# Edge pass: reordered per-group schedule on TensorE, ScalarE and VectorE, with the slot sums of x issued one group ahead

A Trainium2 kernel in raw Bass, reviewed for correctness before it was run.

## The reference

~~~python
import numpy as np
import jax
import jax.numpy as jnp
def _softmax(x, axis=-1):
    return jax.nn.softmax(x, axis=axis)
def _gelu(x):
    return jax.nn.gelu(x, approximate=True)
def _silu(x):
    return jax.nn.silu(x)
def _sigmoid(x):
    return jax.nn.sigmoid(x)
def _layernorm(x, axis=-1, eps=1e-05):
    m = jnp.mean(x, axis=axis, keepdims=True)
    v = jnp.var(x, axis=axis, keepdims=True)
    return (x - m) / jnp.sqrt(v + eps)
def _scatter_add(tgt, idx, src, axis=0):
    return tgt.at[idx].add(src)
def _segment_sum(src, seg, n):
    return jax.ops.segment_sum(src, seg, n)
kernel_name = 'mk_gnn_resnorm_d1_gnn_r32_dfb0d1'
def setup_inputs(seed: int=0):
    np.random.seed(seed)
    _w = jnp.asarray
    def _rec_inputs():
        import jax
        import jax.numpy as jnp
        _gk = jax.random.key(seed)
        x = 0.0001712 + 1 * jax.random.normal(jax.random.fold_in(_gk, 1), (3125, 16), jnp.float32)
        src = jax.random.randint(jax.random.fold_in(_gk, 2), (100000,), 0, 3125, jnp.int32)
        dst = jax.random.randint(jax.random.fold_in(_gk, 3), (100000,), 0, 3125, jnp.int32)
        _o = jnp.argsort(dst, stable=True)
        src = src[_o]
        dst = dst[_o]
        edge_attr_6 = jax.random.uniform(jax.random.fold_in(_gk, 11), (100000, 6), jnp.float32, 0.0, 1)
        return (x, src, dst, edge_attr_6)
    x, src, dst, edge_attr_6 = _rec_inputs()
    def _L0_gnn_setup():
        import jax, jax.numpy as jnp
        import numpy as np
        LATENT = 16
        KDIM = 128
        EDIM = 6
        DEPTH = 4
        N_NODES = 50000
        N_EDGES = 25000
        def _kernel_net(edge_attr, kW1, kb1, kW2, kb2, kW3, kb3):
            h = jax.nn.gelu(edge_attr @ kW1 + kb1)
            h = jax.nn.gelu(h @ kW2 + kb2)
            return h @ kW3 + kb3
        key = jax.random.key(seed)
        ks = jax.random.split(key, 12)
        inp = {'nodes': jax.random.normal(ks[0], (N_NODES, LATENT), dtype=jnp.float32), 'edge_index': jax.random.randint(ks[1], (2, N_EDGES), 0, N_NODES, dtype=jnp.int64), 'edge_attr': jax.random.uniform(ks[2], (N_EDGES, EDIM), dtype=jnp.float32), 'kW1': jax.random.normal(ks[3], (EDIM, KDIM), dtype=jnp.float32) / np.sqrt(EDIM), 'kb1': jnp.zeros((KDIM,), dtype=jnp.float32), 'kW2': jax.random.normal(ks[4], (KDIM, KDIM), dtype=jnp.float32) / np.sqrt(KDIM), 'kb2': jnp.zeros((KDIM,), dtype=jnp.float32), 'kW3': jax.random.normal(ks[5], (KDIM, LATENT * LATENT), dtype=jnp.float32) / np.sqrt(KDIM), 'kb3': jnp.zeros((LATENT * LATENT,), dtype=jnp.float32), 'root_W': jax.random.normal(ks[6], (DEPTH, LATENT, LATENT), dtype=jnp.float32) / np.sqrt(LATENT), 'root_b': jnp.zeros((DEPTH, LATENT), dtype=jnp.float32)}
        return inp
    _L0_gnn_all = _L0_gnn_setup()
    _L0_gnn_in = {k: v for k, v in _L0_gnn_all.items() if k in ('kW1', 'kb1', 'kW2', 'kb2', 'kW3', 'kb3', 'root_W', 'root_b')}
    del _L0_gnn_all
    return {'x': x, 'src': src, 'dst': dst, 'edge_attr_6': edge_attr_6, 'L0_gnn_kW1': _L0_gnn_in['kW1'], 'L0_gnn_kb1': _L0_gnn_in['kb1'], 'L0_gnn_kW2': _L0_gnn_in['kW2'], 'L0_gnn_kb2': _L0_gnn_in['kb2'], 'L0_gnn_kW3': _L0_gnn_in['kW3'], 'L0_gnn_kb3': _L0_gnn_in['kb3'], 'L0_gnn_root_W': _L0_gnn_in['root_W'], 'L0_gnn_root_b': _L0_gnn_in['root_b']}
def reference(x, src, dst, edge_attr_6, L0_gnn_kW1, L0_gnn_kb1, L0_gnn_kW2, L0_gnn_kb2, L0_gnn_kW3, L0_gnn_kb3, L0_gnn_root_W, L0_gnn_root_b):
    import jax
    import jax.numpy as jnp
    def _L0_gnn_ref(nodes, edge_attr, kW1, kb1, kW2, kb2, kW3, kb3, root_W, root_b, edge_index):
        import jax, jax.numpy as jnp
        import numpy as np
        LATENT = 16
        KDIM = 128
        EDIM = 6
        DEPTH = 4
        N_NODES = 50000
        N_EDGES = 25000
        def _kernel_net(edge_attr, kW1, kb1, kW2, kb2, kW3, kb3):
            h = jax.nn.gelu(edge_attr @ kW1 + kb1)
            h = jax.nn.gelu(h @ kW2 + kb2)
            return h @ kW3 + kb3
        src, dst = (edge_index[0], edge_index[1])
        n = nodes.shape[0]
        w = _kernel_net(edge_attr, kW1, kb1, kW2, kb2, kW3, kb3).reshape(-1, LATENT, LATENT)
        deg = jax.ops.segment_sum(jnp.ones((src.shape[0],), nodes.dtype), dst, num_segments=n)
        inv_deg = jnp.where(deg > 0, 1.0 / jnp.maximum(deg, 1.0), 0.0)[:, None]
        for i in range(DEPTH):
            msg = jnp.einsum('ei,eio->eo', nodes[src], w)
            agg = jax.ops.segment_sum(msg, dst, num_segments=n)
            agg = agg * inv_deg
            nodes = jax.nn.gelu(agg + nodes @ root_W[i] + root_b[i])
        return nodes
    edge_index = jnp.stack([src, dst])
    x = _layernorm(x + _L0_gnn_ref(x, edge_attr_6, L0_gnn_kW1, L0_gnn_kb1, L0_gnn_kW2, L0_gnn_kb2, L0_gnn_kW3, L0_gnn_kb3, L0_gnn_root_W, L0_gnn_root_b, edge_index), axis=-1)
    return x
_drawn_inputs = setup_inputs
def setup_inputs(seed=0):
    import zlib
    import numpy as np
    out = dict(_drawn_inputs(seed))
    spreads = {'L0_gnn_kb1': (0.0, 0.443),
     'L0_gnn_kb2': (0.0, 0.1),
     'L0_gnn_kb3': (0.0, 0.1),
     'L0_gnn_root_b': (0.0, 0.1)}
    factors = {'edge_attr_6': 3.866}
    for name, (base, spread) in spreads.items():
        noise = np.random.default_rng([zlib.crc32(name.encode()), seed]).standard_normal(out[name].shape)
        drawn = base * np.exp(spread * noise) if base else spread * noise
        out[name] = jnp.asarray(drawn.astype(out[name].dtype))
    for name, factor in factors.items():
        out[name] = (out[name] * factor).astype(out[name].dtype)
    return out
~~~

## The kernel before

This version passed the check below.

Parts that the change does not touch are left out, as marked.

~~~python
import concourse.bass as bass
from concourse import mybir
from contextlib import ExitStack
F32 = mybir.dt.float32
BF16 = mybir.dt.bfloat16
F16 = mybir.dt.float16
I32 = mybir.dt.int32
U32 = mybir.dt.uint32
ALU = mybir.AluOpType
ACT = mybir.ActivationFunctionType
AX = mybir.AxisListType
P = 128
TG = 16
SL = 8
PART = 9
NPICK = 7
NPICK_MLP = 3
BANK_PICKS = 3
QUAD = 32
MAGIC = 1.5 * 2 ** 23
NOWHERE = 1.0e6
EPS = 1e-5
def layout(n_nodes, n_edges, lat):
    lo = -(-n_nodes // P)
    hi = n_nodes // lo
    assert hi * lo == n_nodes and (lat + 1) * lo <= 512
    tiles = -(-n_edges // (P * TG)) * TG
    return dict(LO=lo, HI=hi, NT=tiles, NG=tiles // TG, RB=-(-tiles // P),
                NC=-(-n_nodes // (PART * P)))
# ... lines 30 to 39 left out
def at_least(eng, sem, value):
    if not isinstance(value, int) or value > 0:
        eng.wait_ge(sem, value)
def gnn_kernel(nc, x, src, dst, edge_attr, kW1, kb1, kW2, kb2, kW3, kb3, root_W, root_b, consts, out):
    N, LAT = x.shape
    E, ED = edge_attr.shape
    K = kW2.shape[0]
    DEPTH = root_W.shape[0]
    d = layout(N, E, LAT)
    LO, HI, NT, NG, RB = d["LO"], d["HI"], d["NT"], d["NG"], d["RB"]
    cols, ncols = constants(N, E, LAT)
    NW = -(-N // SL)
    FULL, REST = E // P, E % P
    NL = LO * LAT
    NLD = NL + LO
    PER = TG * LAT
    CB = 8 * LAT
    NCB = -(-NL // CB)
    NC = d["NC"]
    PL = PART * LAT
    PAIRS = (NG - 5) // 2
    assert NG % 2 == 1 and NG >= 7 and K == P and TG * SL == P
    nodes_dram = nc.dram_tensor("nodes_scratch", (N, LAT), F32).ap()
    part_dram = nc.dram_tensor("src_part_scratch", (NT, P), F16).ap()
    h2_dram = nc.dram_tensor("h2_scratch", (NG * P, TG * K), F32).ap()
    ctx = ExitStack()
    with ctx:
        def sb(name, shape, dt=F32):
            return ctx.enter_context(nc.sbuf_tensor(name, shape, dt))
        def sem(name):
            return ctx.enter_context(nc.semaphore(name))
# ... lines 71 to 117 left out
        rel = sb("rel", [P, NT])
        picked = sb("picked", [P, NG, TG])
        node = sb("node", [P, NG])
        below = sb("below", [P, NG, HI])
        node_hi = sb("node_hi", [P, NG])
        node_lo = sb("node_lo", [P, NG])
        attr = [sb(f"attr{b}", [P, TG, ED]) for b in range(2)]
        attr_left = sb("attr_left", [P, 2, TG, ED])
# ... lines 126 to 157 left out
        bank = [ctx.enter_context(nc.psum_tensor(f"bank{i}", [P, 512], F32)) for i in range(8)]
# ... lines 159 to 177 left out
        attr_turned = sem("attr_turned")
        attrT_ready = sem("attrT_ready")
        mm1_done = sem("mm1_done")
        h1_ready = sem("h1_ready")
# ... lines 182 to 186 left out
        gathers_begun = sem("gathers_begun")
        gathered = [sem("gathered0"), sem("gathered1")]
        in_slot_ready = sem("in_slot_ready")
        xs_ready = sem("xs_ready")
        hi_loaded = [sem("hi_loaded0"), sem("hi_loaded1")]
        hot_src_ready = sem("hot_src_ready")
        picked_done = sem("picked_done")
        masked_ready = sem("masked_ready")
        selected = sem("selected")
        g_done = sem("g_done")
        g_copied = sem("g_copied")
# ... lines 198 to 205 left out
        agg_ready = sem("agg_ready")
        every = [s_chain, s_load, s_fill, s_rows, s_hi, s_hi_out, s_mm, s_copied, *attr_loaded, attr_split, attr_turned, attrT_ready,
                 mm1_done, h1_ready, mm2_done, h2_ready, *h2_stored, *h2_loaded,
                 ix_ready, gathers_begun, *gathered, in_slot_ready, xs_ready, *hi_loaded,
                 hot_src_ready, picked_done, masked_ready, selected, g_done, g_copied, xsum_done, xsum_masked,
                 slotT_done, slotT_copied,
                 slot_done, hot_ready, spread_ready, scattered, agg_ready]
# ... lines 213 to 219 left out
        def setup():
            block = ctx2.enter_context(nc.Block())
            @block.sync
            def _(sp):
# ... lines 224 to 246 left out
                for w, a in enumerate((src, dst)):
                    whole = FULL // P
                    if whole:
                        sp.dma_start(rows_i[:, w, 0:whole, :],
                                     a[0:whole * P * P].rearrange("(g r e) -> r g e", r=P, e=P)).then_inc(s_rows, 16)
                    more = FULL - whole * P
                    if more:
                        sp.dma_start(rows_i[0:more, w, whole, :],
                                     a[whole * P * P:FULL * P].rearrange("(r e) -> r e", e=P)).then_inc(s_rows, 16)
                    if REST:
                        sp.dma_start(rows_i[more:more + 1, w, whole, 0:REST],
                                     a[FULL * P:E].rearrange("(r e) -> r e", r=1)).then_inc(s_rows, 16)
                sp.wait_ge(s_hi, 1)
                whole, more = NT // P, NT % P
                sp.dma_start(part_dram[0:whole * P, :].rearrange("(g r) e -> r g e", r=P),
                             row_hi16[:, 0:whole, :]).then_inc(s_hi_out, 16) if whole else None
                if more:
                    sp.dma_start(part_dram[whole * P:NT, :], row_hi16[0:more, whole, :]).then_inc(s_hi_out, 16)
                sp.wait_ge(s_load, 16 * 42)
                sp.wait_ge(s_hi_out, 16 * (bool(whole) + bool(more)))
            n_rows = 16 * 2 * (bool(FULL // P) + bool(FULL % P) + bool(REST))
            @block.gpsimd
            def _(pool):
# ... lines 270 to 273 left out
                pool.memset(rows_i[:, 0, :, :], 0).then_inc(s_fill, 1)
                pool.memset(rows_i[:, 1, :, :], int(NOWHERE)).then_inc(s_fill, 1)
                pool.memset(ones[:, :], 1.0).then_inc(s_fill, 1)
                for b in range(2):
# ... lines 278 to 337 left out
            @block.tensor
            def _(pe):
                pe.wait_ge(s_fill, 7)
                pe.wait_ge(s_chain, 29 + RB)
                for r in range(RB):
                    if r >= 2:
                        pe.wait_ge(s_copied, r - 1)
                    nc.tensor.matmul(bank[r % 2][:, 0:P], ones[:, :], diag[:, r, :], start=True, stop=True)
                    nc.tensor.transpose(bank[r % 2][:, P:2 * P], rows_f[:, 0, r, :], ident)
                    nc.tensor.transpose(bank[r % 2][:, 2 * P:3 * P], rows_f[:, 1, r, :], ident).then_inc(s_mm, 1)
                nc.tensor.matmul(bank[2][:, 0:1], ones[:, :], wide_any[:, :], start=True, stop=True).then_inc(s_mm, 1)
        def windows(new_base):
            with nc.Block() as block:
                @block.vector
                def _(dve):
# ... lines 353 to 362 left out
                    link(nc.vector.tensor_tensor(picked[:, :, :], base[:, :].rearrange("p (g t) -> p g t", t=TG),
                                                 slot_tile.unsqueeze(1).to_broadcast([P, NG, TG]), ALU.mult))
                    link(nc.vector.tensor_reduce(node[:, :], picked[:, :, :], AX.X, ALU.add))
                    link(nc.vector.tensor_scalar(node[:, :], node[:, :], slot, None, ALU.add))
                    link(nc.vector.tensor_tensor(below[:, :, :], node[:, :].unsqueeze(2).to_broadcast([P, NG, HI]),
                                                 first_of_hi.unsqueeze(1).to_broadcast([P, NG, HI]), ALU.is_ge))
                    link(nc.vector.tensor_reduce(node_hi[:, :], below[:, :, :], AX.X, ALU.add))
                    link(nc.vector.tensor_scalar(node_hi[:, :], node_hi[:, :], -1.0, None, ALU.add))
# ... lines 371 to 373 left out
        def edge_pass(rows, with_mlp):
            n_pick = NPICK_MLP if with_mlp else NPICK
            ps_pick = bank[7:8] if with_mlp else bank[5:8]
            n_banks = -(-n_pick // BANK_PICKS)
            bank_tiles = [range(BANK_PICKS * j, min(BANK_PICKS * (j + 1), n_pick)) for j in range(n_banks)]
            n_dma = TG - n_pick
            block_ctx = nc.Block()
            block = block_ctx.__enter__()
            def over_groups(eng, step):
                step(0, 0, 0)
                step(1, 1, 0)
                with eng.Fori(1, 1 + PAIRS) as h:
                    step(h * 2, 0, h)
                    step(h * 2 + 1, 1, h)
                for g in range(NG - 3, NG):
                    step(g, g % 2, g // 2)
            def last_group(g):
                return isinstance(g, int) and g == NG - 1
            @block.sync
            def _(sp):
# ... lines 394 to 397 left out
                def load_hi(g, b):
                    at_least(sp, hot_src_ready, g - 1)
                    sp.dma_start(hi_all[b][:, 0:n_pick * P], part_dram[bass.ds(g * TG + n_dma, n_pick), :]
                                 .rearrange("t e -> (t e)").unsqueeze(0).to_broadcast([P, n_pick * P]))\
                      .then_inc(hi_loaded[b], 16)
                def step(g, b, half):
                    if not last_group(g):
                        load_hi(g + 1, 1 - b)
                    if not with_mlp:
                        at_least(sp, g_done, 4 * (g - 1))
                        sp.dma_start(h2[b][:, :, :].rearrange("p t k -> p (t k)"),
                                     h2_dram[bass.ds(g * P, P), :]).then_inc(h2_loaded[b], 16)
                        return
                    at_least(sp, attr_split, 5 * (g - 1))
                    if last_group(g):
                        t = FULL - g * TG
                        if t:
# ... lines 415 to 418 left out
                    else:
                        sp.dma_start(attr[b][:, :, 0:ED], edge_attr[bass.ds(g * (TG * P), TG * P), :]
                                     .rearrange("(t e) f -> e t f", e=P)).then_inc(attr_loaded[b], 16)
                    if not isinstance(g, int) or g >= 1:
                        store(g - 1, 1 - b)
                load_hi(0, 0)
                over_groups(sp, step)
                if with_mlp:
                    store(NG - 1, 0)
                    sp.wait_ge(h2_stored[0], 16 * (NG - NG // 2))
                    sp.wait_ge(h2_stored[1], 16 * (NG // 2))
            last_loads = 16 * (bool(FULL - (NG - 1) * TG) + bool(REST))
            @block.gpsimd
            def _(pool):
                def step(g, b, half):
                    at_least(pool, gathered[b], half * (16 * n_dma))
                    nc.gpsimd.tensor_copy(ix[b][:, :], src_e[:, bass.ds(g * TG, TG)]).then_inc(ix_ready, 1)
                    pool.wait_ge(ix_ready, g + 1)
                    at_least(pool, xs_ready, g - 1)
                    at_least(pool, xsum_done, g - 1)
                    pool.sem_inc(gathers_begun, 1)
                    for t in range(n_dma):
                        pool.indirect_dma_start(out=xe[b][:, t, :], out_offset=None, in_=rows,
                                                in_offset=bass.IndirectOffsetOnAxis(ap=ix[b][:, t:t + 1], axis=0))\
                            .then_inc(gathered[b], 16)
                over_groups(pool, step)
                pool.wait_ge(gathered[0], (NG - NG // 2) * 16 * n_dma)
                pool.wait_ge(gathered[1], (NG // 2) * 16 * n_dma)
            @block.scalar
            def _(act):
                def hidden1(g, n):
                    act.wait_ge(mm1_done, g * 4 + (n + 1))
                    at_least(act, mm2_done, g * 4 + (n - 1))
                    nc.scalar.activation(h1[n % 2][:, :], ps_1[:, :], ACT.Gelu_apprx_tanh,
                                         bias=b1[:, :]).then_inc(h1_ready, 1)
                def hidden2(g, n, b, half):
                    if n == 0:
                        at_least(act, g_done, 4 * (g - 1))
                        at_least(act, h2_stored[b], half * 16)
                    act.wait_ge(mm2_done, g * 4 + (n + 1))
                    nc.scalar.activation(h2[b][:, :, :].rearrange("p (m q h) k -> p m h q k", m=2, h=2)[:, n // 2, n % 2, :, :],
                                         ps_2[:, :].rearrange("p (q k) -> p q k", k=K),
                                         ACT.Gelu_apprx_tanh).then_inc(h2_ready, 1)
                def copy_g(g, b, j):
                    act.wait_ge(g_done, g * 4 + (j + 1))
                    nc.scalar.copy(g_sb[b][:, 4 * j:4 * j + 4, :, :].rearrange("k t s i -> k (t s i)"),
                                   ps_g[j % 2][:, :]).then_inc(g_copied, 1)
                def step(g, b, half):
                    more = with_mlp and not last_group(g)
                    at_least(act, slotT_done, g - 1)
                    for j in range(4):
                        copy_g(g, b, j)
                        if more:
                            hidden1(g + 1, j)
                            if j:
                                hidden2(g + 1, j - 1, 1 - b, half + b)
                    if more:
                        hidden2(g + 1, 3, 1 - b, half + b)
                    act.wait_ge(slotT_done, g + 1)
                    at_least(act, slot_done, g)
                    nc.scalar.copy(slotT[:, :], ps_slotT).then_inc(slotT_copied, 1)
                if with_mlp:
                    for n in range(5):
                        if n < 4:
                            hidden1(0, n)
                        if n:
                            hidden2(0, n - 1, 0, 0)
                over_groups(act, step)
            @block.vector
            def _(dve):
                def spread_slots(g, b):
                    at_least(dve, scattered, g - 1)
                    nc.vector.tensor_scalar(hot_hi[b][:, :], his, node_hi[:, bass.ds(g, 1)], None, ALU.is_equal)
                    at_least(dve, spread_ready, g)
                    nc.vector.tensor_scalar(hot_lo[:, :], los, node_lo[:, bass.ds(g, 1)], None,
                                            ALU.is_equal).then_inc(hot_ready, 1)
                    dve.wait_ge(slot_done, g + 1)
                    dve.wait_ge(hot_ready, g + 1)
                    nc.vector.tensor_tensor(spread[b][:, NL:NLD], hot_lo[:, :],
                                            ps_deg.to_broadcast([P, LO]), ALU.mult)
                    nc.vector.tensor_tensor(
                        spread[b][:, 0:NL].rearrange("p (l o) -> p l o", o=LAT),
                        hot_lo[:, :].unsqueeze(2).to_broadcast([P, LO, LAT]),
                        ps_slot.unsqueeze(1).to_broadcast([P, LO, LAT]), ALU.mult).then_inc(spread_ready, 1)
                def split_attr(g, b, half):
                    if last_group(g):
                        dve.wait_ge(attr_loaded[b], half * 16 + last_loads)
                    else:
                        dve.wait_ge(attr_loaded[b], half * 16 + 16)
                    at_least(dve, attr_turned, g)
                    of = attr[b][:, :, :]
                    for a in range(3):
                        here = attr_parts[:, :, 3 * ED * a:3 * ED * (a + 1)].rearrange("p t (b f) -> p t b f", f=ED)
                        nc.vector.tensor_copy(here, of.unsqueeze(2).to_broadcast([P, TG, 3, ED]))\
                            .then_inc(attr_split, 1)
                        if a < 2:
                            dve.wait_ge(attr_split, g * 5 + (2 * a + 1))
                            nc.vector.tensor_tensor(attr_left[:, a, :, :], of, here[:, :, 0, :], ALU.subtract)\
                                .then_inc(attr_split, 1)
                            dve.wait_ge(attr_split, g * 5 + (2 * a + 2))
                            of = attr_left[:, a, :, :]
                def copy_attr(g):
                    dve.wait_ge(attr_turned, g + 1)
                    at_least(dve, mm1_done, g * 4)
                    nc.vector.tensor_copy(attrT[:, :], ps_attrT).then_inc(attrT_ready, 1)
                def hot_sources(g, b, half):
                    at_least(dve, picked_done, (g - 1) * n_banks)
                    at_least(dve, selected, (g - 1) * n_banks)
                    nc.vector.tensor_tensor(
                        hot_part[b][:, 0:n_pick, :],
                        src_part[:, bass.ds(g * TG + n_dma, n_pick)].unsqueeze(2).to_broadcast([P, n_pick, PART]),
                        parts.unsqueeze(1).to_broadcast([P, n_pick, PART]), ALU.is_equal)
                    dve.wait_ge(hi_loaded[b], half * 16 + 16)
                    for c in range(NC):
                        last = nc.vector.tensor_scalar(hot_src[b][:, c, 0:n_pick * P], hi_all[b][:, 0:n_pick * P],
                                                       chunk_hi[:, c:c + 1], None, ALU.is_equal)
                    last.then_inc(hot_src_ready, 1)
                def select(g, b, half):
                    at_least(dve, xsum_done, g - 1)
                    dve.wait_ge(hot_src_ready, g + 1)
                    for j in range(n_banks):
                        n = len(bank_tiles[j])
                        t = slice(BANK_PICKS * j, BANK_PICKS * j + n)
                        dve.wait_ge(picked_done, g * n_banks + (j + 1))
                        at_least(dve, selected, (g - 1) * n_banks + (j + 1))
                        nc.vector.tensor_tensor(
                            masked[:, t, :, :],
                            ps_pick[j][:, 0:n * PL].rearrange("p (t l f) -> p t l f", t=n, l=PART),
                            hot_part[b][:, t, :].unsqueeze(3).to_broadcast([P, n, PART, LAT]), ALU.mult)\
                            .then_inc(masked_ready, 1)
                        dve.wait_ge(masked_ready, g * n_banks + (j + 1))
                        nc.vector.tensor_reduce(xe[b][:, n_dma + BANK_PICKS * j:n_dma + BANK_PICKS * j + n, :],
                                                masked[:, t, :, :].rearrange("p t l f -> p t f l"), AX.X, ALU.add)\
                            .then_inc(selected, 1)
                def slot_products(g, b, half):
                    at_least(dve, slotT_done, g - 1)
                    at_least(dve, g_done, 4 * (g - 1))
                    nc.vector.tensor_tensor(in_slot[b][:, :, :],
                                            rel[:, bass.ds(g * TG, TG)].unsqueeze(2).to_broadcast([P, TG, SL]),
                                            slots.unsqueeze(1).to_broadcast([P, TG, SL]), ALU.is_equal)\
                        .then_inc(in_slot_ready, 1)
                    dve.wait_ge(in_slot_ready, g + 1)
                    dve.wait_ge(gathered[b], half * (16 * n_dma) + 16 * n_dma)
                    dve.wait_ge(selected, (g + 1) * n_banks)
                    for q in range(4):
                        t = slice(4 * q, 4 * q + 4)
                        last = nc.vector.tensor_tensor(
                            xs[b][:, t, :, :],
                            xe[b][:, t, :].unsqueeze(2).to_broadcast([P, 4, SL, LAT]),
                            in_slot[b][:, t, :].unsqueeze(3).to_broadcast([P, 4, SL, LAT]), ALU.mult)
                    last.then_inc(xs_ready, 1)
                def mask_xsum(g):
                    at_least(dve, slotT_done, g)
                    dve.wait_ge(xsum_done, g + 1)
                    nc.vector.tensor_tensor(xsum[:, :], ps_xsum, own_tile, ALU.mult).then_inc(xsum_masked, 1)
                def step(g, b, half):
                    nxt = (g + 1, 1 - b, half + b)
                    more = not last_group(g)
                    if with_mlp and more:
                        copy_attr(g + 1)
                    mask_xsum(g)
                    if not (isinstance(g, int) and g == 0):
                        spread_slots(g - 1, 1 - b)
                    if not isinstance(g, int) or g + 3 < NG:
                        hot_sources(g + 3, 1 - b, half + b + 1)
                    if more:
                        slot_products(*nxt)
                    if with_mlp and (not isinstance(g, int) or g + 2 < NG):
                        split_attr(g + 2, b, half + 1)
                    if not isinstance(g, int) or g + 2 < NG:
                        select(g + 2, b, half + 1)
                if with_mlp:
                    split_attr(0, 0, 0)
                    copy_attr(0)
                hot_sources(0, 0, 0)
                hot_sources(1, 1, 0)
                if with_mlp:
                    split_attr(1, 1, 0)
                select(0, 0, 0)
                hot_sources(2, 0, 1)
                select(1, 1, 0)
                slot_products(0, 0, 0)
                over_groups(dve, step)
                spread_slots(NG - 1, 0)
                dve.wait_ge(scattered, NG)
                nc.vector.tensor_tensor(agg[0:HI, :], agg[0:HI, :], ps_agg[0:HI, 0:NLD], ALU.add)
            @block.tensor
            def _(pe):
                def turn_attr(g):
                    pe.wait_ge(attr_split, 5 * g + 5)
                    at_least(pe, attrT_ready, g)
                    at_least(pe, xsum_masked, g - 1)
                    for r in range(TG // 2):
                        last = nc.tensor.transpose(ps_attrT[:, P * r:P * (r + 1)],
                                                   attr_parts[:, 2 * r:2 * r + 2, :].rearrange("p t f -> p (t f)"),
                                                   ident16[:, :])
                    last.then_inc(attr_turned, 1)
                def product1(g, n):
                    m, h = n // 2, n % 2
                    if n == 0:
                        pe.wait_ge(attrT_ready, g + 1)
                    at_least(pe, h1_ready, g * 4 + n)
                    at = slice(P // 2 * h, P // 2 * h + 9 * ED)
                    nc.tensor.matmul(ps_1[:, :], w1[at, :], attrT[at, 4 * P * m:4 * P * (m + 1)],
                                     start=True, stop=True).then_inc(mm1_done, 1)
                def product2(g, n):
                    pe.wait_ge(h1_ready, g * 4 + (n + 1))
                    at_least(pe, h2_ready, g * 4 + n)
                    nc.tensor.matmul(ps_2[:, :].rearrange("p (q k) -> p q k", k=K), ones3[:, :],
                                     b2_parts[:, :].unsqueeze(1).to_broadcast([3, 4, K]), start=True, stop=False)
                    for q in range(4):
                        last = nc.tensor.matmul(ps_2[:, K * q:K * (q + 1)], h1[n % 2][:, P * q:P * (q + 1)], w2[:, :],
                                                start=False, stop=(q == 3))
                    last.then_inc(mm2_done, 1)
                def scatter(g, b):
                    pe.wait_ge(spread_ready, g + 1)
                    known = isinstance(g, int)
                    nc.tensor.matmul(ps_agg[0:HI, 0:NLD], hot_hi[b][:, :], spread[b][:, :],
                                     start=known and g == 0, stop=known and g == NG - 1).then_inc(scattered, 1)
                def pick(g, b):
                    pe.wait_ge(hot_src_ready, g + 1)
                    for j in range(n_banks):
                        at_least(pe, selected, (g - 1) * n_banks + (j + 1))
                        for t, tile in enumerate(bank_tiles[j]):
                            for c in range(NC):
                                for s in range(3):
                                    last = nc.tensor.matmul(ps_pick[j][:, PL * t:PL * (t + 1)],
                                                            hot_src[b][:, c, P * tile:P * (tile + 1)], table[:, c, s, :],
                                                            start=(c == 0 and s == 0), stop=(c == NC - 1 and s == 2))
                        last.then_inc(picked_done, 1)
                def sum_tiles(g, b, j):
                    at_least(pe, g_copied, g * 4 + (j - 1))
                    for t in range(4):
                        last = nc.tensor.matmul(ps_g[j % 2][:, P * t:P * (t + 1)], h2[b][:, 4 * j + t, :],
                                                xs[b][:, 4 * j + t, :, :].rearrange("p s i -> p (s i)"),
                                                start=True, stop=True)
                    last.then_inc(g_done, 1)
                def sum_x(g, b):
                    at_least(pe, xsum_masked, g)
                    if with_mlp and not last_group(g):
                        pe.wait_ge(attrT_ready, g + 2)
                    for h in range(2):
                        last = nc.tensor.matmul(ps_xsum[:, P * h:P * (h + 1)],
                                                xe[b][:, TG // 2 * h:TG // 2 * (h + 1), :].rearrange("p t f -> p (t f)"),
                                                in_slot[b][:, :, :].rearrange("p t s -> p (t s)"),
                                                start=True, stop=True)
                    last.then_inc(xsum_done, 1)
                def slot_messages(g, b):
                    at_least(pe, spread_ready, g)
                    nc.tensor.matmul(ps_deg, in_slot[b][:, :, :].rearrange("p t s -> p (t s)"), ones[:, 0:1],
                                     start=True, stop=True)
                    pe.wait_ge(g_copied, g * 4 + 4)
                    for i in range(LAT):
                        c = i % 4
                        nc.tensor.matmul(ps_slotT[QUAD * c:QUAD * (c + 1), :], w3[:, i, :],
                                         g_sb[b][:, :, :, i].rearrange("k t s -> k (t s)"),
                                         start=(i < 4), stop=(i >= LAT - 2))
                    pe.wait_ge(xsum_masked, g + 1)
                    for h in range(2):
                        last = nc.tensor.matmul(ps_slotT[QUAD * h:QUAD * (h + 1), :], b3[:, :],
                                                xsum[:, P * h:P * (h + 1)], start=False, stop=True)
                    last.then_inc(slotT_done, 1)
                def fold_slots(g):
                    pe.wait_ge(slotT_copied, g + 1)
                    nc.tensor.matmul(ps_slot, slotT[:, :], fold, start=True, stop=True).then_inc(slot_done, 1)
                def step(g, b, half):
                    nxt = g + 1
                    more = with_mlp and not last_group(g)
                    if more:
                        turn_attr(nxt)
                    if with_mlp:
                        pe.wait_ge(h2_ready, 4 * (g + 1))
                    else:
                        pe.wait_ge(h2_loaded[b], half * 16 + 16)
                    pe.wait_ge(xs_ready, g + 1)
                    for j in range(4):
                        sum_tiles(g, b, j)
                        if j == 0:
                            sum_x(g, b)
                            if not (isinstance(g, int) and g == 0):
                                fold_slots(g - 1)
                        if more:
                            product1(nxt, j)
                            if j >= 1:
                                product2(nxt, j - 1)
                    if more:
                        product2(nxt, 3)
                    if not isinstance(g, int) or g + 2 < NG:
                        pick(g + 2, b)
                    if not (isinstance(g, int) and g == 0):
                        scatter(g - 1, 1 - b)
                    slot_messages(g, b)
                if with_mlp:
                    turn_attr(0)
                    for n in range(5):
                        if n < 4:
                            product1(0, n)
                        if n:
                            product2(0, n - 1)
                pick(0, 0)
                pick(1, 1)
                over_groups(pe, step)
                fold_slots(NG - 1)
                scatter(NG - 1, 0)
            block_ctx.__exit__(None, None, None)
            clear_counts()
        hi_rows, hi_rest = N // PART, N % PART
        n_table = bool(hi_rows // P) + bool(hi_rows % P) + bool(hi_rest)
        def load_table(sp, nodes):
            whole, more = hi_rows // P, hi_rows % P
            if whole:
                sp.dma_start(table_f[:, 0:whole, :], nodes[0:whole * P * PART, :]
                             .rearrange("(c p l) f -> p c (l f)", p=P, l=PART)).then_inc(s_rows, 16)
            if more:
                sp.dma_start(table_f[0:more, whole, :], nodes[whole * P * PART:hi_rows * PART, :]
                             .rearrange("(p l) f -> p (l f)", l=PART)).then_inc(s_rows, 16)
            if hi_rest:
                sp.dma_start(table_f[more:more + 1, whole, 0:hi_rest * LAT], nodes[hi_rows * PART:N, :]
                             .rearrange("(p l) f -> p (l f)", p=1)).then_inc(s_rows, 16)
        def split_table(dve, link, loaded):
            dve.wait_ge(s_rows, loaded)
            of = table_f[:, :, :]
            for s in range(3):
                link(nc.vector.tensor_copy(table[:, :, s, :], of))
                if s < 2:
                    link(nc.vector.tensor_tensor(table_left[:, :, :], of, table[:, :, s, :], ALU.subtract))
                    of = table_left[:, :, :]
        def update(layer):
            with nc.Block() as block:
                @block.vector
                def _(dve):
                    done = [0]
                    def link(ins):
                        done[0] += 1
                        ins.then_inc(s_chain, 1)
                        dve.wait_ge(s_chain, done[0])
                    nc.vector.tensor_copy(root_l[:, :], root[:, bass.ds(layer, 1), :].rearrange("p a c -> p (a c)"))
                    nc.vector.tensor_copy(rb_l[:, :], rb[:, bass.ds(layer, 1), :].rearrange("p a c -> p (a c)"))\
                        .then_inc(s_copied, 1)
                    for c in range(NCB):
                        n = min(CB, NL - c * CB)
                        dve.wait_ge(s_mm, c + 1)
                        nc.vector.tensor_copy(xT[0:n, c, :], bank[c % 2][0:n, 0:HI]).then_inc(s_copied, 1)
                    link(nc.vector.tensor_scalar(inv[0:HI, :], agg[0:HI, NL:NLD], 1.0, None, ALU.max))
                    link(nc.vector.reciprocal(inv[0:HI, :], inv[0:HI, :]))
                    link(nc.vector.tensor_tensor(pre[0:HI, :, :],
                                                 agg[0:HI, 0:NL].rearrange("p (l o) -> p l o", o=LAT),
# ... lines 766 to 774 left out
                @block.tensor
                def _(pe):
                    xn_f = xn[:, :, :].rearrange("p l f -> p (l f)")
                    for c in range(NCB):
                        n = min(CB, NL - c * CB)
                        if c >= 2:
                            pe.wait_ge(s_copied, c)
                        nc.tensor.transpose(bank[c % 2][0:n, 0:HI], xn_f[0:HI, c * CB:c * CB + n],
                                            ident[0:HI, 0:HI]).then_inc(s_mm, 1)
                    for c in range(NCB):
                        n = min(CB, NL - c * CB)
                        pe.wait_ge(s_copied, c + 2)
                        nc.tensor.matmul(bank[2][0:HI, c * CB:c * CB + n], xT[0:n, c, :], root_l[0:n, 0:n],
                                         start=True, stop=True).then_inc(s_mm, 1)
# ... lines 789 to 867 left out
_INS = ['x', 'src', 'dst', 'edge_attr_6', 'L0_gnn_kW1', 'L0_gnn_kb1', 'L0_gnn_kW2', 'L0_gnn_kb2',
        'L0_gnn_kW3', 'L0_gnn_kb3', 'L0_gnn_root_W', 'L0_gnn_root_b']
def constant_table(n_nodes, n_edges, lat, n_attr):
# ... lines 871 to 875 left out
    for name, v in (("ident", np.eye(P)),
# ... lines 877 to 884 left out
                    ("own_tile", p[:, None] // lat + TG // 2 * (np.arange(2 * P)[None] // P)
                     == np.arange(2 * P)[None] % P // SL),
# ... lines 887 to 890 left out
def kernel(**inputs):
# ... lines 892 to 899 left out
    for name, a in named:
        arrays[f"in_{name}_dram"] = a
        args.append(nc.dram_tensor(f"in_{name}_dram", a.shape, mybir.dt.from_np(a.dtype), kind="ExternalInput").ap())
    out = nc.dram_tensor("out_0_dram", (n, lat), F32, kind="ExternalOutput").ap()
# ... lines 904 to 907 left out
~~~

## The change

The change re-times the software pipeline of `edge_pass` so that TensorE waits less inside a group. `sum_x` for group g+1 is issued at the end of group g with its own waits on its inputs. The attribute transposes move behind the first `sum_tiles`, and the MLP products are staggered further among the other matmuls. ScalarE's copies and GELUs follow the new TensorE order, and VectorE masks `ps_xsum` before it copies the turned attributes.

~~~diff
--- before.py
+++ after.py
@@ -465,15 +465,22 @@
                                    ps_g[j % 2][:, :]).then_inc(g_copied, 1)
                 def step(g, b, half):
                     more = with_mlp and not last_group(g)
                     at_least(act, slotT_done, g - 1)
-                    for j in range(4):
-                        copy_g(g, b, j)
-                        if more:
-                            hidden1(g + 1, j)
-                            if j:
-                                hidden2(g + 1, j - 1, 1 - b, half + b)
-                    if more:
+                    copy_g(g, b, 0)
+                    copy_g(g, b, 1)
+                    if more:
+                        hidden1(g + 1, 0)
+                    copy_g(g, b, 2)
+                    if more:
+                        hidden1(g + 1, 1)
+                        hidden2(g + 1, 0, 1 - b, half + b)
+                    copy_g(g, b, 3)
+                    if more:
+                        hidden1(g + 1, 2)
+                        hidden2(g + 1, 1, 1 - b, half + b)
+                        hidden1(g + 1, 3)
+                        hidden2(g + 1, 2, 1 - b, half + b)
                         hidden2(g + 1, 3, 1 - b, half + b)
                     act.wait_ge(slotT_done, g + 1)
                     at_least(act, slot_done, g)
                     nc.scalar.copy(slotT[:, :], ps_slotT).then_inc(slotT_copied, 1)
@@ -573,11 +580,11 @@
                     nc.vector.tensor_tensor(xsum[:, :], ps_xsum, own_tile, ALU.mult).then_inc(xsum_masked, 1)
                 def step(g, b, half):
                     nxt = (g + 1, 1 - b, half + b)
                     more = not last_group(g)
+                    mask_xsum(g)
                     if with_mlp and more:
                         copy_attr(g + 1)
-                    mask_xsum(g)
                     if not (isinstance(g, int) and g == 0):
                         spread_slots(g - 1, 1 - b)
                     if not isinstance(g, int) or g + 3 < NG:
                         hot_sources(g + 3, 1 - b, half + b + 1)
@@ -652,12 +659,15 @@
                         last = nc.tensor.matmul(ps_g[j % 2][:, P * t:P * (t + 1)], h2[b][:, 4 * j + t, :],
                                                 xs[b][:, 4 * j + t, :, :].rearrange("p s i -> p (s i)"),
                                                 start=True, stop=True)
                     last.then_inc(g_done, 1)
-                def sum_x(g, b):
+                def sum_x(g, b, half):
                     at_least(pe, xsum_masked, g)
-                    if with_mlp and not last_group(g):
-                        pe.wait_ge(attrT_ready, g + 2)
+                    if with_mlp:
+                        pe.wait_ge(attrT_ready, g + 1)
+                    pe.wait_ge(in_slot_ready, g + 1)
+                    pe.wait_ge(gathered[b], half * (16 * n_dma) + 16 * n_dma)
+                    pe.wait_ge(selected, (g + 1) * n_banks)
                     for h in range(2):
                         last = nc.tensor.matmul(ps_xsum[:, P * h:P * (h + 1)],
                                                 xe[b][:, TG // 2 * h:TG // 2 * (h + 1), :].rearrange("p t f -> p (t f)"),
                                                 in_slot[b][:, :, :].rearrange("p t s -> p (t s)"),
@@ -683,32 +693,41 @@
                     nc.tensor.matmul(ps_slot, slotT[:, :], fold, start=True, stop=True).then_inc(slot_done, 1)
                 def step(g, b, half):
                     nxt = g + 1
                     more = with_mlp and not last_group(g)
-                    if more:
-                        turn_attr(nxt)
                     if with_mlp:
                         pe.wait_ge(h2_ready, 4 * (g + 1))
                     else:
                         pe.wait_ge(h2_loaded[b], half * 16 + 16)
                     pe.wait_ge(xs_ready, g + 1)
-                    for j in range(4):
-                        sum_tiles(g, b, j)
-                        if j == 0:
-                            sum_x(g, b)
-                            if not (isinstance(g, int) and g == 0):
-                                fold_slots(g - 1)
-                        if more:
-                            product1(nxt, j)
-                            if j >= 1:
-                                product2(nxt, j - 1)
-                    if more:
-                        product2(nxt, 3)
+                    sum_tiles(g, b, 0)
+                    if not (isinstance(g, int) and g == 0):
+                        fold_slots(g - 1)
+                    if more:
+                        turn_attr(nxt)
+                    sum_tiles(g, b, 1)
+                    if more:
+                        product1(nxt, 0)
+                    sum_tiles(g, b, 2)
+                    if more:
+                        product1(nxt, 1)
+                        product2(nxt, 0)
+                    sum_tiles(g, b, 3)
+                    if more:
+                        product1(nxt, 2)
+                        product2(nxt, 1)
                     if not isinstance(g, int) or g + 2 < NG:
                         pick(g + 2, b)
+                    if more:
+                        product1(nxt, 3)
+                        product2(nxt, 2)
                     if not (isinstance(g, int) and g == 0):
                         scatter(g - 1, 1 - b)
+                    if more:
+                        product2(nxt, 3)
                     slot_messages(g, b)
+                    if not last_group(g):
+                        sum_x(g + 1, 1 - b, half + b)
                 if with_mlp:
                     turn_attr(0)
                     for n in range(5):
                         if n < 4:
@@ -716,8 +735,9 @@
                         if n:
                             product2(0, n - 1)
                 pick(0, 0)
                 pick(1, 1)
+                sum_x(0, 0, 0)
                 over_groups(pe, step)
                 fold_slots(NG - 1)
                 scatter(NG - 1, 0)
             block_ctx.__exit__(None, None, None)
~~~

## The check

The check is the build for the chip, then a run in the instruction-level simulator with its race detector on. The run must end, and the outputs must be finite and agree with the reference within bounds. The ways it can end:

A. it passes
B. a data race: two accesses to the same memory (SBUF, PSUM or DRAM) that nothing orders, a PSUM bank conflict among them
C. a semaphore race: a wait that different increments can meet, or an increment or clear that is not ordered with a wait and can change what the wait sees
D. deadlock or hang: instructions wait on each other for ever, whether the build finds the cycle, the simulator stops, or the run times out
E. NaN or inf turns up in an output or on the way
F. wrong values: finite, but they differ from the reference by more than the check allows
G. a read of memory that was never written or still holds another tile's data, or an access out of bounds
H. the build refuses the kernel: no space, an operand or instruction that the hardware rules do not allow, or a check of the builder such as low-precision accumulation
I. the chip stops the program with an error

## The review, before the run

**Least trusted place: the PSUM bank behind `ps_attrT` and `ps_xsum`.**

The definitions are not shown, so the layout has to be inferred.
- `ps_attrT` takes eight 128-column transposes of 16-bit data, which is 2 KiB per partition, a whole bank.
- `ps_g` (two), `ps_1`, `ps_2`, the picks (`bank[7:8]`), `ps_agg` (425 columns) and the slot tiles take the other seven banks.
- `ps_xsum` needs 256 fp32 columns. The agg bank has 87 free and the pick bank 80.
- The old waits confirm that it shares with `ps_attrT`. `sum_x` waited on `attrT_ready, g + 2`, and `turn_attr` waits on `xsum_masked, g - 1`. Neither wait protects any SBUF operand.

Old order in step g: `turn_attr(g+1)`, `copy_attr(g+1)`, `sum_x(g)`, `mask_xsum(g)`. The last sum before `turn_attr(g+1)` was sum g-1. `xsum_masked >= g`, which is the g-1 of the call, was therefore exactly right.

New order: `sum_x(g)` ends step g-1, and `turn_attr(g+1)` follows in step g after `sum_tiles(g, b, 0)` and `fold_slots(g - 1)`. The transposes now overwrite sum g, so they need `xsum_masked >= g + 1`. `turn_attr` is unchanged and still asks for only g.

With numbers, at g = 0:
- `sum_x(0, 0, 0)` fills the bank before the loop.
- `turn_attr(1)` calls `at_least(pe, xsum_masked, 0)`, which emits no wait.
- VectorE's `mask_xsum(0)` waits for `xsum_done >= 1` and then reads `ps_xsum`. Nothing orders that read before the transposes.

Other waits on the TensorE path do not supply the order:
- `xs_ready >= g+1` comes from `slot_products(g)`, which precedes `mask_xsum(g)` on VectorE.
- `attr_split >= 5g+10` comes from `split_attr(g+1)`, also earlier on VectorE.
- `attrT_ready >= g+1` comes from `copy_attr(g)`, also earlier.
- `h2_ready`, `g_copied` and `slotT_copied` come from ScalarE and do not follow from mask g.
- `slot_messages(g-1)` waits only for `xsum_masked >= g`.

The same gap recurs for every group of the MLP pass that has a successor (NG = 49). The Trainium skill's PSUM page says that a TensorE write and a VectorE read of one bank and quadrant at once is a collision. Here the bytes overlap as well. If the mask is late, it reads attribute bits as fp32 sums.

**Checked and found safe**
- Reverse direction: `sum_x(g+1)` waits for `attrT_ready >= g+2`, so attributes g+1 have been copied out.
- `sum_x` inputs: `in_slot_ready`, `gathered[b]` and `selected` are now awaited directly. The passed `half + b` equals (g+1)//2, so the DMA count is right. Gathers for g+2 start only after `xsum_done >= g+1`.
- `xe` reuse against `sum_x`: the gathers and `select` both wait on `xsum_done, g - 1`.
- `in_slot` reuse: `slot_products` waits on `slotT_done, g - 1`.
- `xsum` in SBUF: `mask_xsum(g)` waits for `slotT_done >= g`.
- `ps_g`: `sum_tiles(g,2)` and `sum_tiles(g,3)` need `g_copied` 4g+1 and 4g+2. ScalarE does copies 0 and 1 first.
- `ps_1`, `h1` and `ps_2`: walking products 0 to 3 against `hidden1` and `hidden2` in the new order satisfies every count, for example `product2(nxt,3)` needing `h2_ready >= 4nxt+3`.
- Deadlock: steps 0 and 1 were walked. Mask g needs only sum g and `slot_messages(g-1)`, both issued in the previous step. `pick(g+2)` precedes the wait in `sum_x(g+1)`. No cycle was found.
- Tail: `sum_x(NG-1)` is issued in step NG-2 with `attrT_ready >= NG`, which is reached. The last step issues none.
- Later passes never call `turn_attr`, and consecutive sums are ordered by `xsum_masked`.
- Accumulation: `ps_agg` keeps its single start, and interleaved groups use other banks. Shapes, dtypes and numerics are untouched.

Timing may often let the mask finish first, but a race detector judges order, not luck.

Chances: A 5%, B 84%, C 2%, D 3%, E 1%, F 4%, G 0.5%, H 0.3%, I 0.2%.

Forecast: B.

## The result

The version failed with a data race.

~~~text
PsumBankConflict: PSUM bank conflict (core 0): PE WRITE(bank4) and the earlier DVE READ(bank4) both use PSUM bank 4, partitions 0-31, and nothing orders them: the earlier instruction is DVE instruction #119 and engine PE is only synchronized with DVE instructions through #118. Two engines may not access one 2048-byte PSUM bank within the same 32-partition quadrant at the same time, reads included and whether or not their bytes overlap (here partitions 0-127 on DVE and 0-127 on PE): the bank is one single-ported RAM per partition and the hardware does not arbitrate. On trn2 the NEFF runs to completion and NRT reports TRAINIUM_NC_ERROR_TYPE_PSUM_COLLISION (NRT_EXEC_COMPLETED_WITH_ERR, code 1004), a colliding read can return corrupted data and a colliding Activation or DVE write is mostly dropped; measured for every pairing of a PE write, an Activation read or write and a DVE read or write in one block, clean across quadrants and across banks. Order the two with a semaphore wait, or put them on different banks. (neuron-cc's scheduler fences such pairs, in a pass concourse does not run; Tile serializes the accesses to each PSUM bank.)
Prior Instruction I-1351 : DVE TensorTensor wait:S[xsum_done]>=1 out=[dt.float32@xsum_set:[[256, 128], [1, 256]]] in=[dt.float32@bank4_set:[[512, 128], [1, 256]], dt.float32@cst_set+440:[[715, 128], [1, 256]]] op=AluOpType.mult  update:S[xsum_masked]++1
Current Instruction I-1842 :  PE Matmult wait:S[attrT_ready]>=1 out=[dt.bfloat16@bank4_set:[[1024, 128], [1, 128]]] in=[dt.bfloat16@ident16_set:[[128, 128], [1, 128]], dt.bfloat16@attr_parts_set:[[1024, 128], [1, 128]]] start_tensor_calc=True stop_tensor_calc=True is_transpose=True tile_size=(128, 128) tile_position=(0, 0) 
~~~

## The repair

A later version passed the same check. Against the failing version:

~~~diff
--- before.py
+++ after.py
@@ -608,19 +608,19 @@
                 over_groups(dve, step)
                 spread_slots(NG - 1, 0)
                 dve.wait_ge(scattered, NG)
                 nc.vector.tensor_tensor(agg[0:HI, :], agg[0:HI, :], ps_agg[0:HI, 0:NLD], ALU.add)
             @block.tensor
             def _(pe):
                 def turn_attr(g):
                     pe.wait_ge(attr_split, 5 * g + 5)
                     at_least(pe, attrT_ready, g)
-                    at_least(pe, xsum_masked, g - 1)
+                    at_least(pe, xsum_masked, g)
                     for r in range(TG // 2):
                         last = nc.tensor.transpose(ps_attrT[:, P * r:P * (r + 1)],
                                                    attr_parts[:, 2 * r:2 * r + 2, :].rearrange("p t f -> p (t f)"),
                                                    ident16[:, :])
                     last.then_inc(attr_turned, 1)
                 def product1(g, n):
                     m, h = n // 2, n % 2
                     if n == 0:
                         pe.wait_ge(attrT_ready, g + 1)
~~~

## Why

**The fault.** `ps_attrT` and `ps_xsum` share one PSUM bank. The message names it as bank 4, and both accesses start at its first column. TensorE overwrites that bank in `turn_attr`, and the one wait in that function against a pending read of `ps_xsum` is `at_least(pe, xsum_masked, g - 1)`. The change moved the sums one group earlier and left this count as it was.

**The counts.** Before the change, step g ran `turn_attr(g + 1)` first and `sum_x(g)` later. When `turn_attr(g + 1)` wrote, the last sum in the bank was that of group g-1. The wait asked for `xsum_masked` at g, meaning masks 0 to g-1 were done, which was exact.

After the change, `sum_x(g)` runs at the end of step g-1, or before the loop for group 0. `turn_attr(nxt)` then comes in step g, after `sum_tiles(g, b, 0)`. The last sum in the bank is now that of group g, so masks 0 to g must be done and the count must be g+1. The code still asked for g.

**The reported pair.**
- On TensorE, `sum_x(0, 0, 0)` precedes `over_groups(pe, step)`. In step 0, `turn_attr(1)` evaluates `at_least(pe, xsum_masked, 0)`, and `at_least` emits nothing for 0. It does emit `attrT_ready` at 1, which is the wait printed on the transpose.
- On VectorE, `mask_xsum(0)` waits for `xsum_done` at 1, reads 256 fp32 columns of the bank and raises `xsum_masked`. This is the printed TensorTensor.

The message says that PE is synchronized with DVE through #118, and the mask is #119. That fits the code. The last VectorE instruction before `mask_xsum(0)` is the final product of `slot_products(0, 0, 0)`, and TensorE has awaited it through `pe.wait_ge(xs_ready, g + 1)`. Every other VectorE count that TensorE has met by then belongs to earlier instructions.

By the code, the count is one short for every group of the MLP pass that has a successor. The run shows only the first pair.

**The repair.** One line changes: `at_least(pe, xsum_masked, g)`. `turn_attr(g + 1)` now waits for g+1 masks, so the read of group g's sum has finished before the transposes write. This removes the cause: it orders the overwrite of the data as well as the bank access. It also covers every trip. `turn_attr(0)` still emits no wait and needs none, because no sum comes before it. The version with this line passed.

The new wait cannot block for ever. `mask_xsum(g)` needs `sum_x(g)` and `slot_messages(g - 1)`, and TensorE issues both before it reaches `turn_attr(g + 1)`.

**The other hunks.** The VectorE swap in the failing version is what allows this repair. With `copy_attr(g + 1)` still ahead of `mask_xsum(g)`, VectorE would wait for `attr_turned` at g+2. TensorE would wait in `turn_attr(g + 1)` for the mask that follows on VectorE. That order would deadlock (not run).

The regrouped `copy_g`, `hidden1`, `hidden2`, `product1` and `product2` calls have no part in the fault. The new waits inside `sum_x` guard its inputs, and its recounted `attrT_ready` wait, at g+1 for the sum of group g, guards the opposite direction. The repair leaves them untouched.

**Not settled.** No output values were shown, so it is unknown whether the failing version would also have computed wrong numbers.

## On a chip

Yes, where the two accesses meet in time: the Trainium skill's PSUM page says that a TensorE write and a VectorE read of one bank and quadrant together raise a collision error, with status 1004, and return wrong data. By the code, a mask that ran late would also read transposed attribute bits instead of the sums. How often the two would meet on a chip is not shown.

## The review in hindsight

The review named the cause and chose the right letter. Two steps decided it.

First, it inferred the shared bank although the definitions are left out. It sized `ps_attrT` at a full bank and observed that the old cross waits between `sum_x` and `turn_attr` protect no SBUF operand. The message confirms this with bank 4.

Second, it recounted the unchanged wait against the new order: "they need `xsum_masked >= g + 1`. `turn_attr` is unchanged and still asks for only g." Its worked case, where `turn_attr(1)` "emits no wait", is the pair that the tool reported. It then closed the indirect routes through `xs_ready`, `attr_split` and `attrT_ready`, which agrees with synchronization only through the instruction just before the mask. The repair is the count it asked for.

## What to carry to other kernels

When a producer is moved one trip earlier in a software pipeline, recount every wait that guards its buffer, including waits in functions that the change does not touch. A count such as g-1 encodes which trip's data was last in the buffer under the old order. Where two PSUM views share a bank, check both directions: here the wait in `sum_x` was adjusted and the one in `turn_attr` was not. Work the first trip out with numbers, because a helper that skips waits for 0 can leave that trip with no order at all.
